# A change to a kernel

A Trainium2 kernel in raw Bass. Each change is traced through the code before it is run; then its result is given, and at the end why.

## The inputs

From the reference program:

~~~python
kernel_name = 'mk_gnn_preln_d2_gnn_r32_a006a5'
~~~

The reference program's inputs, by name, type and shape:

~~~text
x: float32 [3125, 64]
src: int32 [103125]
dst: int32 [103125]
edge_attr_32: float32 [103125, 32]
L0_gnn_W_att: float32 [4, 64, 64]
L0_gnn_a_src: float32 [4, 64]
L0_gnn_a_dst: float32 [4, 64]
L0_gnn_W_g: float32 [64, 64]
L0_gnn_b_g: float32 [64]
L0_gnn_W_w: float32 [128, 64]
L0_gnn_b_w: float32 [64]
L1_gnn_W1: float32 [5, 64, 128]
L1_gnn_b1: float32 [5, 128]
L1_gnn_W2: float32 [5, 128, 64]
L1_gnn_b2: float32 [5, 64]
L1_gnn_We1: float32 [5, 32, 64]
L1_gnn_be1: float32 [5, 64]
L1_gnn_We2: float32 [5, 64, 64]
L1_gnn_be2: float32 [5, 64]
L1_gnn_res_w: float32 [5]
L1_gnn_dot_scale: float32 [5]
L1_gnn_ln_g: float32 [5, 64]
L1_gnn_ln_b: float32 [5, 64]
~~~

## The kernel

This version passes the check below. Parts that the changes do not touch are left out, as marked.

~~~python
from contextlib import ExitStack
import numpy as np
import concourse.bass as bass
from concourse import mybir
from concourse.alu_op_type import AluOpType as ALU
ACT = mybir.ActivationFunctionType
AX = mybir.AxisListType
F32 = mybir.dt.float32
BF16 = mybir.dt.bfloat16
F16 = mybir.dt.float16
I32 = mybir.dt.int32
P = 128
N, F, E, ED = 3125, 64, 103125, 32
H, L = 4, 5
F2 = 2 * F
K = 8
SL = 4
T = -(-E // (P * K)) * K
EP = P * T
CH = T // K
LOOPS = CH // SL - 1
# ... lines 22 to 34 stand in the diff
W1R = F + H
W2R = 2 * F + 1
WH = F + 1
WG = F + H * WH
# ... lines 39 to 42 left out
LEAK = 0.1
EPS = 1e-5
C_W1 = 0
# ... lines 46 to 59 stand in the diff
    def done(self, ins):
        self.n += 1
        ins.then_inc(self.sem, 1)
        return self.n
    def wait(self, n):
        self.eng.wait_ge(self.sem, self.base + n)
    def then(self, ins):
        self.wait(self.done(ins))
def build(nc, x, src, dst, attr, W_att, a_src, a_dst, W_g, b_g, W_w, b_w, W1, b1, W2, b2, We1, be1, We2, be2,
          res_w, dot_scale, ln_g, ln_b, out):
    ctx = ExitStack()
    with ctx:
        def sb(name, shape, dt=F32):
            return ctx.enter_context(nc.sbuf_tensor(name, shape, dt))
        def sem(name):
            return ctx.enter_context(nc.semaphore(name))
# ... lines 76 to 82 stand in the diff
        tableh = dram("tableh", (N, F))
        rows1 = dram("rows1", (EP + 1, F))
        rows2 = dram("rows2", (EP + 1, WG))
# ... lines 86 to 88 left out
        src_i = sb("src_i", [P, T], I32)
        dst_i = sb("dst_i", [P, T], I32)
        dst_f = sb("dst_f", [P, T])
# ... lines 92 to 98 left out
        es_w = sb("es_w", [P, T, H])
        arena = sb("arena", [P, NJ * WG + 4 * K * WG])
# ... lines 101 to 104 left out
        sm_a = union[:, 0:T * H].rearrange("p (t h) -> p t h", h=H)
        sm_b = union[:, T * H:2 * T * H].rearrange("p (t h) -> p t h", h=H)
# ... lines 107 to 119 stand in the diff
        be_tmp = flat4[:, L * F:L * F + L * F // 2].bitcast(BF16).rearrange("p (l f) -> p l f", l=L)
        be_parts = sb("be_parts", [96, L, F], BF16)
# ... lines 122 to 126 left out
        attr_c = cross_flat[:, 4 * P:8 * P].rearrange("p (b d) -> p b d", b=2)
        gring = sb("gring", [P, SL * K * W2R])
        pack = es_w[:, :, :].rearrange("p t h -> p (t h)")[:, 0:L * CW].rearrange("p (l c) -> p l c", l=L)
        gather1 = gring[:, 0:SL * K * W1R].rearrange("p (s k w) -> p s k w", s=SL, k=K)
        gather2 = gring[:, :].rearrange("p (s k w) -> p s k w", s=SL, k=K)
        gatherg = gring[:, 0:SL * K * F].rearrange("p (s k w) -> p s k w", s=SL, k=K)
        stage = arena[:, NJ * WG:]
        msg2 = stage[:, 0:2 * K * WG].rearrange("p (b k w) -> p b k w", b=2, k=K)
        run2 = stage[:, 2 * K * WG:].rearrange("p (b k w) -> p b k w", b=2, k=K)
        t1 = stage[0:NQ, 0:NJ * W1R].rearrange("q (j w) -> q j w", w=W1R)
        t2 = stage[0:NQ, NJ * W1R:NJ * (W1R + W2R)].rearrange("q (j w) -> q j w", w=W2R)
        t_floats = NJ * (W1R + W2R)
# ... lines 139 to 159 stand in the diff
        run_t = by_lane[:, :].rearrange("p (b f k) -> p b f k", b=2, k=K)
# ... lines 161 to 167 left out
        ident = sb("ident", [P, P])
        below = sb("below", [P, P])
        above = sb("above", [P, P])
# ... lines 171 to 176 stand in the diff
        agg = sb("agg", [NQ, NJ, F])
# ... lines 178 to 192 left out
        pen_m = sb("pen_m", [P, 2, P])
# ... lines 194 to 209 left out
        psum = ctx.enter_context(nc.psum_tensor("psum", [P, 8, 512], F32))
# ... lines 211 to 238 left out
        cur_n_ready, cur_ready, z_sb = sem("cur_n_ready"), sem("cur_ready"), sem("z_sb")
# ... lines 240 to 251 stand in the diff
        src_in = [sem(f"src_in{b}") for b in range(2)]
# ... lines 253 to 258 left out
        def chunk_rows(rows, c, width):
            return rows[0:EP, :].rearrange("(p t) w -> p t w", p=P)[:, bass.ds(c * K, K), 0:width]
        def uses(s, n=SL):
# ... lines 262 to 267 stand in the diff
            return 5 * n + 2
# ... lines 269 to 276 left out
        def _(sp):
            sp.dma_start(xin[:, :, :], x.rearrange("(q j) f -> q j f", j=NJ)).then_inc(x_in, 16)
# ... lines 279 to 283 left out
            for to, of in ((src_i, src), (dst_i, dst)):
                sp.dma_start(to[0:P - 1, :], of[0:(P - 1) * T].rearrange("(p t) -> p t", p=P - 1))\
                    .then_inc(edges_in, 16)
                sp.dma_start(to[P - 1:P, 0:LAST], of[(P - 1) * T:E].rearrange("(p t) -> p t", p=1))\
                    .then_inc(edges_in, 16)
# ... lines 289 to 296 stand in the diff
            sp.wait_ge(consts_set, 2)
# ... lines 298 to 300 left out
            for rows, width in ((rows1, F), (rows2, WG), (rowsg, F)):
                sp.dma_start(rows[EP:EP + 1, :], zeros[0:1, 0:width]).then_inc(ed_zeroed, 16)
            pad = T - LAST
            rows = 13
# ... lines 305 to 307 left out
            sp.dma_start(attr_last[0:LAST, :], attr[(P - 1) * T:E, :]).then_inc(attr_padded, 16)
# ... lines 309 to 317 left out
            sp.dma_start(b2_rows[:, :, :], b2.partition_broadcast(NQ)).then_inc(weights_in, 16)
            sp.dma_start(lnp[:, :, 0:F], ln_g.partition_broadcast(NQ)).then_inc(weights_in, 16)
            sp.dma_start(lnp[:, :, F:2 * F], ln_b.partition_broadcast(NQ)).then_inc(weights_in, 16)
# ... lines 321 to 326 stand in the diff
                if c >= 2:
                    sp.wait_ge(at_ps, c - 1)
                most = attr[0:(P - 1) * T, :].rearrange("(p t) d -> p t d", p=P - 1)[:, c * K:(c + 1) * K, :]
# ... lines 330 to 333 left out
            sp.wait_ge(ed_zeroed, 96)
# ... lines 335 to 346 stand in the diff
                    sp.wait_ge(t2h_ready, 1)
# ... lines 348 to 351 left out
            for c in range(CH):
                sp.wait_ge(gat_steps, (c + 3) * K)
                sp.dma_start(chunk_rows(rows2, c, WG), run2[:, c % 2, :, :]).then_inc(rows2_out[c % 2], 16)
            sp.wait_ge(pack_zero, 1)
# ... lines 356 to 368 stand in the diff
                    sp.dma_start(to, of).then_inc(pack_in, 16)
            def load_edges(l, c):
# ... lines 371 to 386 stand in the diff
                sp.dma_start(chunk_rows(rowsg, c, F), run1[:, n % SL, :, :]).then_inc(rowsg_out[n % SL], 16)
            def store_table(l):
# ... lines 389 to 397 stand in the diff
            store_table(0)
            for l in range(L):
# ... lines 400 to 408 left out
            sp.dma_start(out.rearrange("(q j) f -> q j f", j=NJ), xin[:, :, :]).then_inc(out_done, 16)
            sp.wait_ge(out_done, 16)
        @block.gpsimd
        def _(pool):
            def settle():
                pool.sem_inc(passed[0], 1)
# ... lines 415 to 420 stand in the diff
            pool.memset(above[:, :], 1.0).then_inc(consts_set, 1)
            pool.wait_ge(consts_set, 4)
            pool.affine_select(out=ident[:, :], in_=ident[:, :], compare_op=ALU.not_equal, fill=1.0, base=0,
# ... lines 424 to 446 left out
            def gather_chunk(c, s, table, ring, ready, cols):
                for k in range(cols):
                    pool.indirect_dma_start(ring[:, s, k, :], None, table,
                                            bass.IndirectOffsetOnAxis(ap=src_i[:, c * K + k:c * K + k + 1], axis=0))\
                        .then_inc(ready[s], 16)
# ... lines 452 to 487 left out
            for b in range(2):
                pool.wait_ge(rows2_out[b], 16 * uses(b, 2))
            settle()
            gather_nodes(rows2, agg2, agg_in)
            pool.memset(pack, 0.0).then_inc(pack_zero, 1)
            pool.memset(mask_x[:, :, :, 0:1], 0.0).then_inc(mask_x_zero, 1)
            for l in range(L):
                pool.wait_ge(table_out, (l + 1) * (NG * 16))
                settle()
                for c in range(CH):
                    n = l * CH + c
# ... lines 499 to 505 stand in the diff
                gather_nodes(rowsg, agg, agg_in)
        def es_group(act, copy, g):
# ... lines 508 to 512 left out
            copy(t1[:, grp(g), F:F + H], scores[:, :, 0:H]).then_inc(es_sb, 1)
            copy(ed_sb[:, grp(g), :], scores[:, :, H:2 * H]).then_inc(es_sb, 1)
        @block.scalar
        def _(act):
            copy = nc.scalar.copy
            def settle():
                act.sem_inc(passed[2], 1)
# ... lines 520 to 526 left out
            copy(wattT[:, :, :], psum[0:F, 0, 0:H * F].rearrange("p (h i) -> p h i", h=H)).then_inc(v_Tsb, 1)
            act.wait_ge(v_ps, 1)
            copy(vvec[:, :], psum[0:F, 1, 0:2 * H]).then_inc(v_sb, 1)
# ... lines 530 to 554 stand in the diff
            act.wait_ge(w_arg, 1)
            nc.scalar.activation(es_w[:, :, :], es_w[:, :, :], ACT.Exp).then_inc(w_ready, 1)
            def messages(c, s, n):
# ... lines 558 to 565 left out
                copy(msg2[:, s % 2, :, 0:F], gather2[:, s, :, 0:F]).then_inc(hopcopy, 1)
# ... lines 567 to 572 left out
            for j in range(NJ + 1):
                if j < NJ:
                    act.wait_ge(aT_ps, j + 1)
                    copy(aT[:, j % 2, 0:2, :], psum[:, 5, 0:2 * P].rearrange("p (c q) -> p c q", c=2)[:, :, 0:NQ])
                    copy(aT[0:F, j % 2, 2, :], psum[0:F, 5, 2 * P:2 * P + NQ]).then_inc(aT_sb, 1)
                if j:
                    act.wait_ge(catT_ps, j)
                    nc.scalar.activation(catT[:, :], psum[:, 6, 0:NQ], ACT.Identity, scale=cat_s[:, 0:1],
                                         bias=cat_s[:, 1:2]).then_inc(catT_sb, 1)
                if j >= GJ and j % GJ == 3:
                    act.wait_ge(ln_var, NG + j // GJ)
                    ln_sqrt(j // GJ - 1).then_inc(ln_std, 1)
# ... lines 585 to 596 stand in the diff
                     .rearrange("p (k n) -> p k n", n=P)[:, :, 0:NQ]).then_inc(xT_sb, 1)
            def biased(l, g):
                act.wait_ge(y_ps, l * NG + (g + 1))
                y = psum[:, 2:4, :].rearrange("p b n -> p (b n)")[:, 0:GJ * P]\
# ... lines 601 to 617 stand in the diff
                        act.wait_ge(edge_steps, run_done(n - 2))
                    of = mask[:, c * K + 1:(c + 1) * K].unsqueeze(1).to_broadcast([P, F, K - 1])
                    copy(mask_x[:, n % 2, :, 1:K], of).then_inc(mask_set, 1)
                def by_rows(c):
                    n = l * CH + c
                    s = n % SL
                    act.wait_ge(edge_steps, run_done(n))
                    if n >= SL:
# ... lines 626 to 636 stand in the diff
                if more:
                    act.wait_ge(e_ready, l * CH + CH)
# ... lines 639 to 653 left out
            act.wait_ge(pack_in, N_PACK * 16)
# ... lines 655 to 671 left out
        def _(pe):
            mm = nc.tensor.matmul
            def settle():
                pe.sem_inc(passed[1], 1)
            pe.wait_ge(consts_set, N_CONSTS)
            pe.wait_ge(att_in, 48)
            for h in range(H):
                ins = nc.tensor.transpose(psum[0:F, 0, h * F:(h + 1) * F], watt[:, h, :], ident[0:F, 0:F])
            ins.then_inc(v_T, 1)
            pe.wait_ge(v_Tsb, 1)
            for a in range(2):
                for h in range(H):
                    ins = mm(psum[0:F, 1, a * H + h:a * H + h + 1], wattT[:, h, :], avec[:, a, h:h + 1],
                             start=True, stop=True)
            ins.then_inc(v_ps, 1)
            def transpose_group(x_tile, bank, signal):
                for k in range(GJ):
                    ins = nc.tensor.transpose(psum[0:F, bank + k // 4, (k % 4) * P:(k % 4) * P + NQ],
                                              x_tile[:, k, :], ident[0:NQ, 0:NQ])
                ins.then_inc(signal, 1)
            pe.wait_ge(h0_ready, 1)
            transpose_group(t1[:, grp(0), 0:F], 2, h0_T)
            pe.wait_ge(v_sb, 1)
# ... lines 695 to 702 stand in the diff
                for k in range(GJ):
                    ins = mm(psum[0:NQ, 1, 64 + k * 2 * H:64 + (k + 1) * 2 * H], hT[:, k, :], vvec[:, :],
                             start=True, stop=True)
                ins.then_inc(es_ps, 1)
# ... lines 707 to 710 left out
            for a in range(2):
                ins = mm(psum[:, 0, a * P:(a + 1) * P], ones[:, :], diag[:, a, :], start=True, stop=True)
            ins.then_inc(bc_ready, 1)
            degree = psum[0:NQ, 7, 0:NJ]
            mm(degree, zero16[:, :], zero16[:, 0:NJ], start=True, stop=False)
            def degrees(c, s):
                pe.wait_ge(hot_ready, c + 1)
                settle()
                for k in range(K):
                    ins = mm(degree, hot_q[:, s % 2, :, k], hot_j[:, s % 2, :, k], start=False, stop=False)
                ins.then_inc(hot_used, 1)
            def transpose_attr(c):
                b = c % 2
                pe.wait_ge(nat_in[b], 32 * (c // 2 + 1))
                if c >= 2:
                    pe.wait_ge(at_sb, c - 1)
                settle()
# ... lines 728 to 740 stand in the diff
                if j >= 2:
                    pe.wait_ge(cross_sb, j - 1)
                nc.tensor.transpose(psum[:, 2 + j % 2, 0:NQ], crossq[:, j, :], ident[0:NQ, 0:NQ]).then_inc(cross_T, 1)
            def tails_group(g, tail, ready, used, base):
# ... lines 745 to 747 left out
                for k in range(GJ):
                    ins = mm(psum[0:NQ, 4 + g % 3, k * F:(k + 1) * F], cross[:, g * GJ + k, :], tail,
                             start=True, stop=True)
                ins.then_inc(ready, 1)
# ... lines 752 to 772 left out
            for i in range(NJ + 2):
# ... lines 774 to 785 left out
                if i >= 2:
# ... lines 787 to 793 left out
                    ins = mm(o, catT[:, :], ww_sb[:, :], start=False, stop=True)
# ... lines 795 to 806 left out
            def node_mlp(l, tail):
# ... lines 808 to 812 left out
                for g in range(NG):
                    pe.wait_ge(xT_sb, l * NG + (g + 1))
                    settle()
                    for k in range(GJ):
                        ins = mm(psum[:, 2 + k // 4, (k % 4) * P:(k % 4) * P + NQ], cur_n[0:F, C_W1:C_W1 + F2], hT[:, k, :],
                                 start=True, stop=True)
                    ins.then_inc(y_ps, 1)
# ... lines 820 to 826 left out
                    settle()
                    for k in range(GJ):
# ... lines 829 to 845 stand in the diff
                    pe.wait_ge(hot_done, n // 2 + 1)
# ... lines 847 to 861 stand in the diff
                    mm(psum[:, 2 + b, :], ones16[:, :], cur_be[:, :].unsqueeze(1).to_broadcast([96, K, F]),
                       start=True, stop=False, skip_group_check=True)
# ... lines 864 to 882 stand in the diff
            def tail_g(l):
# ... lines 884 to 893 left out
        def _(dve):
            tt = nc.vector.tensor_tensor
            ts = nc.vector.tensor_scalar
            stt = nc.vector.scalar_tensor_tensor
# ... lines 898 to 903 left out
            def square_sum(st, n, g):
                st.wait(n)
                st.then(tt(sq[:, :, :], cen[:, g % 2, :, :], cen[:, g % 2, :, :], ALU.mult))
                nc.vector.tensor_reduce(st_var[:, g % 2, :], sq[:, :, :], AX.X, ALU.add).then_inc(ln_var, 1)
# ... lines 908 to 924 left out
            dve.wait_ge(x_in, 16)
# ... lines 926 to 933 stand in the diff
            st.done(nc.vector.memset(mask[:, 0:1], 0.0))
            st.done(nc.vector.memset(pen[:, T:T + 1], -BIG))
# ... lines 936 to 945 left out
            st.then(tt(r16[:, :], dst_f[:, :], d25[:, :], ALU.subtract))
            dve.wait_ge(consts_set, N_CONSTS)
# ... lines 948 to 955 stand in the diff
            def running_sums(to, c, rows, steps, n, between):
                prev = run1[:, (to - 1) % SL, K - 1, :]
                for k in range(K):
                    stt(run1[:, to, k, :], prev, mask[:, bass.ds(c * K + k, 1)], rows[:, k, :], ALU.mult, ALU.add)\
                        .then_inc(steps, 1)
# ... lines 961 to 966 stand in the diff
                    dve.wait_ge(rows1_out[s], 16 * (c // SL))
                def between(k):
                    if k == 0:
                        dve.wait_ge(hot_used, c + 1)
                        tt(hot_q[:, s % 2, :, :], q16[:, c * K:(c + 1) * K].unsqueeze(1).to_broadcast([P, NQ, K]),
                           qcol[:, :, :], ALU.is_equal)
# ... lines 973 to 978 stand in the diff
            be = Steps(dve, be_steps)
            be.then(nc.vector.tensor_copy(be_tmp[:, :, :], be_rows[:, :, :]))
# ... lines 981 to 986 left out
            for i in range(LOOPS):
                for s in range(SL):
# ... lines 989 to 994 stand in the diff
            dve.wait_ge(rowoff_ps, 1)
            st.then(nc.vector.tensor_copy(rowoff[:, :], psum[0:NQ, 4, 0:1]))
# ... lines 997 to 1000 left out
            ts(last_i[:, :], lastc, float(EP), None, ALU.add).then_inc(last_ready, 1)
# ... lines 1002 to 1011 left out
            st.done(tt(crossq, bounds, first.unsqueeze(2).to_broadcast([NQ, NJ, P]), ALU.is_gt))
# ... lines 1013 to 1018 stand in the diff
                                                     ALU.add, ALU.max))
# ... lines 1020 to 1106 left out
            def residual(g):
                dve.wait_ge(x1_ps, g + 1)
                tt(x1[:, grp(g), :], xin[:, grp(g), :], psum[0:NQ, 7, 0:GJ * F].rearrange("q (k f) -> q k f", f=F),
                   ALU.add).then_inc(x1_used, 1)
# ... lines 1111 to 1118 left out
            def one_hot(pair, j0, j1):
                b = pair % 2
# ... lines 1121 to 1127 stand in the diff
                dve.wait_ge(h_sb, l * NG + NG)
                st.then(nc.vector.tensor_copy(parts[:, :, 0, :], hsb[:, :, :]))
# ... lines 1130 to 1132 left out
            def leaky(l, g):
                dve.wait_ge(z_sb, l * NG + (g + 1))
                stt(yp[:, :, :], z[:, :, :], LEAK, z[:, :, :], ALU.mult, ALU.max).then_inc(y_sb, 1)
            def add_b2(l, g):
                dve.wait_ge(h_ps, l * NG + (g + 1))
                tt(hsb[:, grp(g), :], psum[0:NQ, 7, 0:GJ * F].rearrange("q (k f) -> q k f", f=F),
                   b2_rows[:, bass.ds(l, 1), :].to_broadcast([NQ, GJ, F]), ALU.add).then_inc(h_sb, 1)
            def edge_sums(l, gs):
# ... lines 1141 to 1143 left out
                def edge_chunk(c):
                    n = l * CH + c
                    s, b = n % SL, n % 2
                    def piece(i):
                        at = (1 - b) * PIECES + i
# ... lines 1149 to 1161 stand in the diff
                    dve.wait_ge(edge_steps, msg_done(n))
                    first = msgg[:, b, :, 0]
                    if c:
                        stt(first, run_t[:, 1 - b, :, K - 1], mask[:, c * K:c * K + 1], first, ALU.mult, ALU.add)\
                            .then_inc(edge_steps, 1)
                    else:
                        dve.sem_inc(edge_steps, 1)
                    piece(2)
                    dve.wait_ge(edge_steps, carry_done(n))
# ... lines 1171 to 1173 left out
                    for f in (0, F // 2):
                        half = slice(f, f + F // 2)
                        nc.vector.tensor_tensor_scan(run_t[:, b, half, :].rearrange("p f k -> p (f k)"),
                                                     mask_x[:, b, half, :].rearrange("p f k -> p (f k)"),
                                                     msgg[:, b, half, :].rearrange("p f k -> p (f k)"), 0.0, ALU.mult, ALU.add)\
                            .then_inc(edge_steps, 1)
# ... lines 1180 to 1245 left out
            node_norm(L - 1, gs, False)
            dve.wait_ge(x_ready, (L + 1) * NG)
# ... lines 1248 to 1254 stand in the diff
def kernel(x, src, dst, edge_attr_32, **weights):
# ... lines 1256 to 1263 left out
    for i, a in enumerate(ordered):
        a = np.ascontiguousarray(a)
        arrays[f"in_{i}_dram"] = a
        args.append(nc.dram_tensor(f"in_{i}_dram", a.shape, mybir.dt.from_np(a.dtype), kind="ExternalInput").ap())
# ... lines 1268 to 1270 left out
~~~

## The check

Each version is built for the chip and then run in the instruction-level simulator with its race detector on. The run must end, and the outputs must be finite and agree with the reference within bounds. A version can fail by a data race, a semaphore race, a deadlock, NaN or inf, wrong values, a read of memory that it has not written, or a refusal by the build. The simulator fills memory that was never written with NaN and refuses most reads of bytes that still belong to an earlier tile.

## Change 1, to the kernel above

~~~diff
--- before.py
+++ after.py
@@ -22,13 +22,16 @@
 FULL = LOOPS * SL
 LAST = E - (P - 1) * T
 ON_ACT = 4
-KPE = 2
-PE_COLS = CH * KPE
-KP = K - KPE
+KPE = (2, 3)
+KMAX = max(KPE)
+WIDE = sum(KPE) * P
+PE_COLS = CH * KMAX
 PIECES = 4
 NJ = 25
-HOT = 2 * NJ * 2 * KPE * P // 2
+NJA = 20
+HOT = 2 * NJA * WIDE // 2
 PAIRS = (5 * CH + 1) // 2
+ACT_RING = 5
 NQ = N // NJ
 GJ = 5
 NG = NJ // GJ
@@ -46,14 +49,10 @@
 C_W2 = C_W1 + F2
 C_B1 = C_W2 + F
 CN = C_B1 + 1
-C_E1 = 0
-C_E2 = C_E1 + 2 * P
-C_BE1 = C_E2 + P
-CE = C_BE1 + 1
+CE = P
 CW = CN + CE
-C_E2N = CE
-C_BE1N = C_E2N + P
-CP = C_BE1N + 1
+C_BE1 = 2 * P
+CE1 = C_BE1 + 1
 class Steps:
     def __init__(self, eng, sem, base=0):
         self.eng, self.sem, self.base, self.n = eng, sem, base, 0
@@ -76,7 +75,7 @@
         def dram(name, shape, dt=F32):
             return nc.dram_tensor(name, shape, dt, kind="Internal").ap()
         attr_last = dram("attr_last", (T, ED))
-        attr_t = dram("attr_t", (CH, P, 2 * P))
+        acts = dram("acts", (L, CH, P, 4 * P))
         pe_src = dram("pe_src", (PE_COLS, P), F16)
         table1 = dram("table1", (N, W1R))
         table2 = dram("table2", (N, W2R))
@@ -107,13 +106,13 @@
         d25 = union[:, 2 * T * H:2 * T * H + T]
         reached = union[:, 2 * T * H:2 * T * H + H * P].rearrange("p (h n) -> p h n", h=H)
         zeros = union[:, 0:T * H // 2]
-        hot = arena[0:NQ, 0:HOT].bitcast(BF16).rearrange("q (b j d n) -> q b j d n", b=2, j=NJ, d=2)
+        hot_a = arena[0:NQ, 0:HOT].bitcast(BF16).rearrange("q (b j n) -> q b j n", b=2, j=NJA)
         node_id = sb("node_id", [NQ, NJ])
-        src_row = dst_f[0:NQ, 0:2 * KPE * P].bitcast(F16).rearrange("q (b d n) -> q b d n", b=2, d=2)
+        src_row = dst_f[0:NQ, 0:WIDE].bitcast(F16).rearrange("q (b n) -> q b n", b=2)
         q16 = union[:, T * H:T * H + T // 2].bitcast(F16)
         r16 = union[:, T * H + T // 2:T * H + T].bitcast(F16)
         src_cols = sb("src_cols", [P, PE_COLS])
-        src_T = sb("src_T", [P, 2, P], F16)
+        src_T = sb("src_T", [P, 3, P], F16)
         diag4 = sb("diag4", [P, H, P])
         flat4 = diag4[0:96, :, :].rearrange("p h n -> p (h n)")
         be_rows = flat4[:, 0:L * F].rearrange("p (l f) -> p l f", l=L)
@@ -139,21 +138,24 @@
         after = 2 * K * WG
         highest = stage[:, after:after + T * H].rearrange("p (t h) -> p t h", h=H)
         from_right = gring[:, 0:T * H].rearrange("p (t h) -> p t h", h=H)
+        act_out_ring = stage[:, after:after + ACT_RING * 4 * P].rearrange("p (r n) -> p r n", r=ACT_RING)
+        be_leak = sb("be_leak", [P, L])
+        e1_at = after + T * H
+        e1 = stage[:, e1_at:e1_at + L * CE1].rearrange("p (l c) -> p l c", l=L)
+        assert ACT_RING * 4 * P <= T * H and e1_at + L * CE1 <= 4 * K * WG - WG
         used = [HOT - NJ * WG]
         def part(width):
             used[0] += width
             return stage[:, used[0] - width:used[0]]
         beyond = SL * K * F
-        attr_T = gring[:, beyond:beyond + SL * 2 * P].rearrange("p (s d) -> p s d", s=SL)
-        msgg = gring[:, beyond + SL * 2 * P:beyond + SL * 2 * P + 2 * K * F].rearrange("p (b f k) -> p b f k", b=2, k=K)
-        act_p = part(8 * P).rearrange("p (b n) -> p b n", b=2)
-        act_n = part(8 * P).rearrange("p (b n) -> p b n", b=2)
+        msgg = gring[:, beyond:beyond + 2 * K * F].rearrange("p (b f k) -> p b f k", b=2, k=K)
+        act_in = part(SL * 4 * P).rearrange("p (s n) -> p s n", s=SL)
         cat2 = gring[0:NQ, 0:2 * GJ * (H + 1) * F].rearrange("q (b k w) -> q b k w", b=2, k=GJ)
         aT = gring[:, 2 * GJ * (H + 1) * F:2 * GJ * (H + 1) * F + 6 * NQ].rearrange("p (b c q) -> p b c q", b=2, c=3)
         yp = part(GJ * NQ).rearrange("p (k n) -> p k n", k=GJ)
         z = part(GJ * NQ).rearrange("p (k n) -> p k n", k=GJ)
         cur_n = part(CN)
-        cur = part(CP)
+        cur = part(CE)
         hsb = part(NJ * F)[0:NQ, :].rearrange("q (j f) -> q j f", j=NJ)
         run1 = sb("run1", [P, SL, K, F])
         by_lane = sb("by_lane", [P, 2 * K * F])
@@ -171,6 +173,9 @@
         zero16 = sb("zero16", [P, NQ], BF16)
         ones = sb("ones", [P, P])
         xin = sb("xin", [NQ, NJ, F])
+        hot_b = (xin[:, :, :].rearrange("q j f -> q (j f)"),
+                 es_w[0:NQ, :, :].rearrange("p t h -> p (t h)")[:, L * CW:])
+        hot_b = [v[:, 0:(NJ - NJA) * WIDE // 2].bitcast(BF16).rearrange("q (j n) -> q j n", n=WIDE) for v in hot_b]
         x_nodes = sb("x_nodes", [NQ, 2 * NJ * F])
         x1 = x_nodes[:, 0:NJ * F].rearrange("q (j f) -> q j f", f=F)
         xg = x_nodes[:, NJ * F:].rearrange("q (j f) -> q j f", f=F)
@@ -240,12 +245,14 @@
         xT_ps, xT_sb, y_ps, y_sb, h_ps, h_sb, table_out = (sem(n) for n in (
             "xT_ps", "xT_sb", "y_ps", "y_sb", "h_ps", "h_sb", "table_out"))
         gg_ready = [sem(f"gg_ready{s}") for s in range(SL)]
-        attr_in = [sem(f"attr_in{s}") for s in range(SL)]
-        at_ps, at_sb, ye_ps, ye_sb, e_ready, edge_steps = (sem(n) for n in (
-            "at_ps", "at_sb", "ye_ps", "ye_sb", "e_ready", "edge_steps"))
+        act_ready = [sem(f"act_ready{s}") for s in range(SL)]
+        at_ps, at_sb, ya_ps, ya_sb, e_ready, edge_steps = (sem(n) for n in (
+            "at_ps", "at_sb", "ya_ps", "ya_sb", "e_ready", "edge_steps"))
+        e1_zero, e1_in, bc_used = sem("e1_zero"), sem("e1_in"), sem("bc_used")
+        be_leak_set, ya_z = sem("be_leak_set"), sem("ya_z")
         rowsg_out = [sem(f"rowsg_out{s}") for s in range(SL)]
         nat_in = [sem(f"nat_in{b}") for b in range(2)]
-        attr_out = [sem(f"attr_out{b}") for b in range(2)]
+        act_out = [sem(f"act_out{l}") for l in range(L)]
         mask_set, mask_x_zero, rows_ready = sem("mask_set"), sem("mask_x_zero"), sem("rows_ready")
         src_cols_set, src_T_ps, src_T_sb, pe_src_out = (sem(n) for n in (
             "src_cols_set", "src_T_ps", "src_T_sb", "pe_src_out"))
@@ -262,6 +269,12 @@
             return len(range(s, CH, n))
         def node_rows(table):
             return table.rearrange("(q j) w -> q j w", j=NJ)
+        def hot_at(pair, j):
+            b = pair % 2
+            return hot_a[:, b, j, :] if j < NJA else hot_b[b][:, j - NJA, :]
+        def found(n):
+            b = n % 2
+            return psum[:, 4 + b:6 + b, :].rearrange("p b n -> p (b n)").rearrange("p (m n) -> p m n", n=2 * P)[:, 0:KPE[b], 0:3 * F]
         def sum_done(n):
             return 5 * n + 1
         def msg_done(n):
@@ -289,8 +302,9 @@
             for g in range(NG):
                 if g == NG - 1:
                     sp.wait_ge(src_T_sb, 1)
-                    sp.dma_start(pe_src[0:P, :], src_T[:, 0, :]).then_inc(pe_src_out, 16)
-                    sp.dma_start(pe_src[P:, :], src_T[0:PE_COLS - P, 1, :]).then_inc(pe_src_out, 16)
+                    for i in range(3):
+                        rows = min(P, PE_COLS - i * P)
+                        sp.dma_start(pe_src[i * P:i * P + rows, :], src_T[0:rows, i, :]).then_inc(pe_src_out, 16)
                 sp.wait_ge(es_sb, 2 * g + 2)
                 sp.dma_start(node_rows(table1)[:, grp(g), :], t1[:, grp(g), :]).then_inc(t1_out, 16)
             sp.dma_start(node_rows(ed_nodes), ed_sb[:, :, :]).then_inc(ed_out, 16)
@@ -321,6 +335,17 @@
             with nc.allow_non_contiguous_dma(reason="one number per layer"):
                 sp.dma_start(lnp[:, :, 2 * F], dot_scale.partition_broadcast(NQ)).then_inc(weights_in, 16)
                 sp.dma_start(lnp[:, :, 2 * F + 1], res_w.partition_broadcast(NQ)).then_inc(weights_in, 16)
+            sp.wait_ge(e1_zero, 1)
+            with nc.allow_non_contiguous_dma(reason="bias vectors"):
+                for q in range(4):
+                    col = (q // 2) * P + (q % 2) * F
+                    sp.dma_start(e1[q * ED:(q + 1) * ED, :, col:col + F], We1.rearrange("l a d -> a l d")).then_inc(e1_in, 16)
+                for q in range(2):
+                    sp.dma_start(e1[q * F:(q + 1) * F, :, C_BE1], be1.rearrange("l d -> d l")).then_inc(e1_in, 16)
+            def store_acts(c):
+                for l in range(L):
+                    sp.wait_ge(ya_sb, c * L + l + 1)
+                    sp.dma_start(acts[l, c, :, :], act_out_ring[:, l, :]).then_inc(act_out[l], 16)
             def load_nat(c):
                 b = c % 2
                 to = attr_nat[:, b, :].rearrange("p (k d) -> p k d", d=ED)
@@ -335,12 +360,13 @@
             load_nat(0)
             load_nat(1)
             for c in range(CH):
-                sp.wait_ge(at_sb, c + 1)
-                sp.dma_start(attr_t[c, :, :], attr_c[:, c % 2, :]).then_inc(attr_out[c % 2], 16)
                 if c + 2 < CH:
                     load_nat(c + 2)
+                if c:
+                    store_acts(c - 1)
                 sp.wait_ge(hop_steps, (c + 1) * K)
                 sp.dma_start(chunk_rows(rows1, c, F), run1[:, c % SL, :, :]).then_inc(rows1_out[c % SL], 16)
+            store_acts(CH - 1)
             for g in range(NG):
                 sp.wait_ge(t2_ready, g + 1)
                 if g == 0:
@@ -356,13 +382,8 @@
             loads = [(pack[0:F, :, C_W1:C_W1 + F2], W1.rearrange("l d m -> d l m")),
                      (pack[:, :, C_W2:C_W2 + F], W2.rearrange("l m d -> m l d")),
                      (pack[:, :, C_B1], b1.rearrange("l m -> m l"))]
-            for q in range(4):
-                col = C_E1 + (q // 2) * P + (q % 2) * F
-                loads.append((pack[q * ED:(q + 1) * ED, :, CN + col:CN + col + F], We1.rearrange("l a d -> a l d")))
             for q in range(2):
-                col = C_E2 + q * F
-                loads.append((pack[q * F:(q + 1) * F, :, CN + col:CN + col + F], We2.rearrange("l d e -> d l e")))
-                loads.append((pack[q * F:(q + 1) * F, :, CN + C_BE1], be1.rearrange("l d -> d l")))
+                loads.append((pack[q * F:(q + 1) * F, :, CN + q * F:CN + (q + 1) * F], We2.rearrange("l d e -> d l e")))
             assert len(loads) == N_PACK
             with nc.allow_non_contiguous_dma(reason="bias vectors"):
                 for to, of in loads:
@@ -371,16 +392,16 @@
                 n = l * CH + c
                 s = n % SL
                 if n >= SL:
-                    sp.wait_ge(ye_ps, n - SL + 1)
-                sp.dma_start(attr_T[:, s, :], attr_t[c, :, :]).then_inc(attr_in[s], 16)
+                    sp.wait_ge(e_ready, n - SL + 1)
+                sp.dma_start(act_in[:, s, :], acts[l, c, :, :]).then_inc(act_ready[s], 16)
                 if n % 2 == 0:
                     if n >= SL:
                         sp.wait_ge(hot_done, n // 2 - 1)
                     for d in range(2):
-                        at = (n + d) % CH * KPE
-                        of = pe_src[at:at + KPE, :].rearrange("m e -> (m e)")
-                        sp.dma_start(src_row[:, n // 2 % 2, d, :], of.partition_broadcast(NQ))\
-                            .then_inc(src_in[n // 2 % 2], 16)
+                        at = (n + d) % CH * KMAX
+                        of = pe_src[at + KMAX - KPE[d]:at + KMAX, :].rearrange("m e -> (m e)")
+                        sp.dma_start(src_row[:, n // 2 % 2, d * KPE[0] * P:(d * KPE[0] + KPE[d]) * P],
+                                     of.partition_broadcast(NQ)).then_inc(src_in[n // 2 % 2], 16)
             def store_g(l, c):
                 n = l * CH + c
                 sp.wait_ge(rows_ready, n + 1)
@@ -389,9 +410,9 @@
                 for g in range(NG):
                     sp.wait_ge(h_sb, l * NG + (g + 1))
                     sp.dma_start(node_rows(tableh)[:, grp(g), :], hsb[:, grp(g), :]).then_inc(table_out, 16)
-            for b in range(2):
-                sp.wait_ge(attr_out[b], 16 * uses(b, 2))
-            sp.wait_ge(pe_src_out, 32)
+            for l in range(L):
+                sp.wait_ge(act_out[l], 16 * CH)
+            sp.wait_ge(pe_src_out, 48)
             sp.wait_ge(x_ready, NG)
             for c in range(SL):
                 load_edges(0, c)
@@ -415,6 +436,7 @@
             pool.memset(eps_f[:, :], F * F * EPS).then_inc(eps_set, 1)
             pool.memset(src_i[:, :], 0).then_inc(pads_set, 1)
             pool.memset(dst_i[:, :], 4095).then_inc(pads_set, 1)
+            pool.memset(e1[:, :, :], 0.0).then_inc(e1_zero, 1)
             pool.memset(ident[:, :], 0.0).then_inc(consts_set, 1)
             pool.memset(zeros[:, :], 0.0).then_inc(consts_set, 1)
             pool.memset(below[:, :], 1.0).then_inc(consts_set, 1)
@@ -499,7 +521,7 @@
                     if n >= SL:
                         pool.wait_ge(edge_steps, msg_done(n - SL))
                         settle()
-                    gather_chunk(c, n % SL, tableh, gatherg, gg_ready, KP)
+                    gather_chunk(c, n % SL, tableh, gatherg, gg_ready, K - KPE[n % 2])
                 for s in range(SL):
                     pool.wait_ge(rowsg_out[s], 16 * len(range(s, (l + 1) * CH, SL)))
                 settle()
@@ -530,25 +552,38 @@
             for g in range(NG):
                 if g == NG - 1:
                     act.wait_ge(src_T_ps, 1)
-                    copy(src_T[:, 0, :], psum[:, 6, 0:P])
-                    copy(src_T[0:PE_COLS - P, 1, :], psum[0:PE_COLS - P, 6, P:2 * P]).then_inc(src_T_sb, 1)
+                    copy(src_T[:, 0:2, :], psum[:, 6, 0:2 * P].rearrange("p (i e) -> p i e", i=2))
+                    copy(src_T[0:PE_COLS - 2 * P, 2, :], psum[0:PE_COLS - 2 * P, 6, 2 * P:3 * P]).then_inc(src_T_sb, 1)
                 es_group(act, copy, g)
             copy(t2[:, :, F:2 * F], t1[:, :, 0:F]).then_inc(t2h_ready, 1)
             act.wait_ge(weights_in, N_WEIGHTS * 16)
             act.wait_ge(consts_set, N_CONSTS)
             nc.scalar.activation(cat_s[0:F, 0:1], ident[0:F, 0:1], ACT.Copy, scale=0.0, bias=1.0 / H).then_inc(packed, 1)
             nc.scalar.activation(cat_s[F:P, 0:1], ident[F:P, 0:1], ACT.Copy, scale=0.0, bias=1.0).then_inc(packed, 1)
+            def leaked(c):
+                for l in range(L):
+                    i = c * L + l
+                    act.wait_ge(ya_ps, i + 1)
+                    if c:
+                        act.wait_ge(act_out[l], 16 * c)
+                        settle()
+                    nc.scalar.activation(act_out_ring[:, l, :], psum[:, i % 4, :], ACT.Identity, bias=be_leak[:, l:l + 1],
+                                         scale=LEAK).then_inc(ya_z, 1)
+            act.wait_ge(e1_in, 96)
+            nc.scalar.mul(be_leak[:, :], e1[:, :, C_BE1], LEAK).then_inc(be_leak_set, 1)
+            act.wait_ge(be_leak_set, 1)
             for c in range(CH):
                 b = c % 2
                 act.wait_ge(at_ps, c + 1)
                 if c >= 2:
-                    act.wait_ge(attr_out[b], 16 * (c // 2))
+                    act.wait_ge(ya_ps, (c - 1) * L)
                     settle()
                 copy(attr_c[:, b, :], psum[:, 4 + b, 0:2 * P]).then_inc(at_sb, 1)
+                if c:
+                    leaked(c - 1)
                 act.wait_ge(g1_ready[c % SL], 16 * K * (c // SL + 1))
                 copy(es_w[:, c * K:(c + 1) * K, :], gather1[:, c % SL, :, F:F + H]).then_inc(es_done, 1)
-            for b in range(2):
-                act.wait_ge(attr_out[b], 16 * uses(b, 2))
+            leaked(CH - 1)
             for j in range(NJ):
                 act.wait_ge(cross_T, j + 1)
                 copy(cross[:, j, :], psum[:, 2 + j % 2, 0:NQ]).then_inc(cross_sb, 1)
@@ -585,12 +620,8 @@
             def node_weights(l):
                 copy(cur_n[:, :], pack[:, bass.ds(l, 1), 0:CN].rearrange("p a c -> p (a c)")).then_inc(cur_n_ready, 1)
             def edge_weights(l):
-                copy(cur[:, 0:CE], pack[:, bass.ds(l, 1), CN:].rearrange("p a c -> p (a c)")).then_inc(cur_ready, 1)
+                copy(cur[:, :], pack[:, bass.ds(l, 1), CN:].rearrange("p a c -> p (a c)")).then_inc(cur_ready, 1)
                 copy(cur_be[:, :], be_parts[:, bass.ds(l, 1), :].rearrange("p a f -> p (a f)")).then_inc(cur_ready, 1)
-                act.wait_ge(cur_ready, l * 4 + 2)
-                nc.scalar.mul(cur[:, C_E2N:C_E2N + P], cur[:, C_E2:C_E2 + P], -LEAK).then_inc(cur_ready, 1)
-                nc.scalar.mul(cur[:, C_BE1N:C_BE1N + 1], cur[:, C_BE1:C_BE1 + 1], -1.0).then_inc(cur_ready, 1)
-                act.wait_ge(cur_ready, l * 4 + 4)
             def copy_xT(l, g):
                 act.wait_ge(xT_ps, l * NG + (g + 1))
                 copy(hT[:, :, :], psum[0:F, 0:2, :].rearrange("p b n -> p (b n)")[:, 0:GJ * P]
@@ -601,17 +632,6 @@
                     .rearrange("p (k n) -> p k n", n=P)[:, :, 0:NQ]
                 nc.scalar.activation(z[:, :, :], y, ACT.Identity, bias=cur_n[:, C_B1:C_B1 + 1]).then_inc(z_sb, 1)
             def edge_acts(l):
-                def relu_edges(c):
-                    n = l * CH + c
-                    b = n % 2
-                    act.wait_ge(ye_ps, n + 1)
-                    if n >= 2:
-                        act.wait_ge(e_ready, n - 1)
-                        settle()
-                    nc.scalar.activation(act_p[:, b, :], psum[:, b, :], ACT.Relu, bias=cur[:, C_BE1:C_BE1 + 1])\
-                        .then_inc(ye_sb, 1)
-                    nc.scalar.activation(act_n[:, b, :], psum[:, b, :], ACT.Relu, bias=cur[:, C_BE1N:C_BE1N + 1],
-                                         scale=-1.0).then_inc(ye_sb, 1)
                 def spread_mask(c):
                     n = l * CH + c
                     if n >= 2:
@@ -626,11 +646,9 @@
                         act.wait_ge(rowsg_out[s], 16 * (n // SL))
                         settle()
                     copy(run1[:, s, :, :], run_t[:, n % 2, :, :].rearrange("p f k -> p k f")).then_inc(rows_ready, 1)
-                relu_edges(0)
                 spread_mask(0)
                 for c in range(CH):
                     if c + 1 < CH:
-                        relu_edges(c + 1)
                         spread_mask(c + 1)
                     by_rows(c)
             def node_acts(l, more):
@@ -695,8 +713,10 @@
             for g in range(NG):
                 if g == NG - 1:
                     pe.wait_ge(src_cols_set, 1)
-                    nc.tensor.transpose(psum[:, 6, 0:P], src_cols[:, 0:P], ident[:, :])
-                    nc.tensor.transpose(psum[0:PE_COLS - P, 6, P:2 * P], src_cols[:, P:], ident[:, :]).then_inc(src_T_ps, 1)
+                    for i in range(3):
+                        rows = min(P, PE_COLS - i * P)
+                        ins = nc.tensor.transpose(psum[0:rows, 6, i * P:(i + 1) * P], src_cols[:, i * P:i * P + rows], ident[:, :])
+                    ins.then_inc(src_T_ps, 1)
                 pe.wait_ge(h0_Tsb, g + 1)
                 if g:
                     pe.wait_ge(es_sb, 2 * g)
@@ -728,13 +748,32 @@
                 for u in range(2):
                     ins = nc.tensor.transpose(psum[:, 4 + b, u * P:(u + 1) * P], attr_nat[:, b, u * P:(u + 1) * P], ident[:, :])
                 ins.then_inc(at_ps, 1)
+            def first_halves(c):
+                b = c % 2
+                pe.wait_ge(at_sb, c + 1)
+                settle()
+                for l in range(L):
+                    i = c * L + l
+                    if i >= 4:
+                        pe.wait_ge(ya_sb, i - 3)
+                        settle()
+                    for u in range(2):
+                        ins = mm(psum[:, i % 4, u * 2 * P:(u + 1) * 2 * P], e1[:, l, u * P:(u + 1) * P], attr_c[:, b, :],
+                                 start=True, stop=True)
+                    ins.then_inc(ya_ps, 1)
             pe.sem_inc(hot_used, 2)
+            pe.wait_ge(bc_used, 2)
+            pe.wait_ge(e1_in, 96)
             for c in range(CH):
                 transpose_attr(c)
+                if c:
+                    first_halves(c - 1)
                 degrees(c, c % SL)
+            first_halves(CH - 1)
             mm(degree, zero16[:, :], zero16[:, 0:NJ], start=False, stop=True).then_inc(deg_ready, 1)
             pe.wait_ge(rowtot, 1)
             pe.wait_ge(at_sb, CH)
+            pe.wait_ge(ya_sb, CH * L)
             mm(psum[0:NQ, 4, 0:1], above[0:NQ, 0:NQ], incl[:, NJ - 1:NJ], start=True, stop=True).then_inc(rowoff_ps, 1)
             pe.wait_ge(crossq_ready, 1)
             for j in range(NJ):
@@ -829,17 +868,6 @@
                         ins = mm(psum[0:NQ, 7, k * F:(k + 1) * F], yp[:, k, :], cur_n[:, C_W2:C_W2 + F], start=True, stop=True)
                     ins.then_inc(h_ps, 1)
             def edge_products(l):
-                def first_half(c):
-                    n = l * CH + c
-                    s, b = n % SL, n % 2
-                    pe.wait_ge(attr_in[s], 16 * (n // SL + 1))
-                    if n >= 2:
-                        pe.wait_ge(ye_sb, 2 * (n - 1))
-                    settle()
-                    for u in range(2):
-                        ins = mm(psum[:, b, u * 2 * P:(u + 1) * 2 * P], cur[:, C_E1 + u * P:C_E1 + (u + 1) * P],
-                                 attr_T[:, s, :], start=True, stop=True)
-                    ins.then_inc(ye_ps, 1)
                 def look_up(c):
                     n = l * CH + c
                     b = n % 2
@@ -847,15 +875,16 @@
                     if n >= 2:
                         pe.wait_ge(edge_steps, sum_done(n - 2))
                     settle()
-                    for m in range(KPE):
+                    for m in range(KPE[b]):
+                        at = (b * KPE[0] + m) * P
                         for j in range(NJ):
-                            ins = mm(psum[:, 4 + 3 * b, m * 3 * F:(m + 1) * 3 * F], hot[:, n // 2 % 2, j, b, m * P:(m + 1) * P],
+                            ins = mm(found(n)[:, m, :], hot_at(n // 2, j)[:, at:at + P],
                                      parts[:, j, :, :].rearrange("q a f -> q (a f)"), start=(j == 0), stop=(j == NJ - 1))
                     ins.then_inc(found_ps, 1)
                 def second_half(c):
                     n = l * CH + c
                     b = n % 2
-                    pe.wait_ge(ye_sb, (n + 1) * 2)
+                    pe.wait_ge(act_ready[n % SL], 16 * (n // SL + 1))
                     if n >= 2:
                         pe.wait_ge(edge_steps, msg_done(n - 2))
                     settle()
@@ -864,19 +893,14 @@
                     for u in range(4):
                         o = psum[:, 2 + b, u * P:(u + 1) * P]
                         at = ((u % 2) * 2 + u // 2) * P
-                        mm(o, act_p[:, b, at:at + P], cur[:, C_E2:C_E2 + P], start=False, stop=False, skip_group_check=True)
-                        ins = mm(o, act_n[:, b, at:at + P], cur[:, C_E2N:C_E2N + P], start=False,
-                                 stop=(u == 3), skip_group_check=True)
+                        ins = mm(o, act_in[:, n % SL, at:at + P], cur[:, :], start=False, stop=(u == 3), skip_group_check=True)
                     ins.then_inc(e_ready, 1)
-                pe.wait_ge(cur_ready, l * 4 + 4)
-                first_half(0)
+                pe.wait_ge(cur_ready, l * 2 + 2)
                 pe.wait_ge(parts_ready, l + 1)
                 settle()
                 for c in range(CH):
-                    if c + 1 < CH:
-                        first_half(c + 1)
+                    second_half(c)
                     look_up(c)
-                    second_half(c)
                 pe.wait_ge(rows_ready, (l + 1) * CH)
                 pe.wait_ge(edge_steps, run_done(l * CH + CH - 1))
                 settle()
@@ -926,8 +950,8 @@
             for g in range(NG + 1):
                 norm_relu(st, xin, g, t1, g, h0_ready)
             dve.wait_ge(edges_in, 64)
-            st.done(nc.vector.tensor_copy(src_cols[:, :].rearrange("p (c m) -> p c m", m=KPE),
-                                          src_i[:, :].rearrange("p (c k) -> p c k", k=K)[:, :, K - KPE:]))
+            st.done(nc.vector.tensor_copy(src_cols[:, :].rearrange("p (c m) -> p c m", m=KMAX),
+                                          src_i[:, :].rearrange("p (c k) -> p c k", k=K)[:, :, K - KMAX:]))
             dve.wait_ge(dve_steps, st.n)
             ts(src_cols[:, :], src_cols[:, :], float(MID), None, ALU.subtract).then_inc(src_cols_set, 1)
             st.then(nc.vector.tensor_copy(dst_f[:, :], dst_i[:, :]))
@@ -948,8 +972,9 @@
             ts(diag[:, 0, :], ident[:, :], dst_f[:, T - 1:T], None, ALU.mult)
             ts(diag[:, 1, :], ident[:, :], dst_f[:, 0:1], None, ALU.mult).then_inc(diag_ready, 1)
             dve.wait_ge(bc_ready, 1)
-            st.done(ts(pen_m[:, 0, :], psum[:, 0, 0:P], dst_f[:, 0:1], None, ALU.is_equal))
-            st.then(ts(pen_m[:, 1, :], psum[:, 0, P:2 * P], dst_f[:, T - 1:T], None, ALU.is_equal))
+            ts(pen_m[:, 0, :], psum[:, 0, 0:P], dst_f[:, 0:1], None, ALU.is_equal).then_inc(bc_used, 1)
+            ts(pen_m[:, 1, :], psum[:, 0, P:2 * P], dst_f[:, T - 1:T], None, ALU.is_equal).then_inc(bc_used, 1)
+            dve.wait_ge(bc_used, 2)
             st.done(tt(pen_m[:, 0, :], pen_m[:, 0, :], below[:, :], ALU.mult))
             st.then(tt(pen_m[:, 1, :], pen_m[:, 1, :], above[:, :], ALU.mult))
             st.then(ts(pen_m[:, :, :], pen_m[:, :, :], 1.0, BIG, ALU.subtract, ALU.mult))
@@ -961,6 +986,11 @@
                     prev = run1[:, to, k, :]
                     between(k)
                     dve.wait_ge(steps, n + (k + 1))
+            def leaky_edges(c, l):
+                i = c * L + l
+                dve.wait_ge(ya_z, i + 1)
+                stt(act_out_ring[:, l, :], psum[:, i % 4, :], e1[:, l, C_BE1:C_BE1 + 1], act_out_ring[:, l, :],
+                    ALU.add, ALU.max).then_inc(ya_sb, 1)
             def hop_chunk(c, s, n):
                 dve.wait_ge(g1_ready[s], n * (16 * K))
                 if c >= SL:
@@ -973,6 +1003,8 @@
                     if k == 1:
                         tt(hot_j[:, s % 2, :, :], r16[:, c * K:(c + 1) * K].unsqueeze(1).to_broadcast([P, NJ, K]),
                            jcol[:, :, :], ALU.is_equal).then_inc(hot_ready, 1)
+                    if c and 2 <= k < 2 + L:
+                        leaky_edges(c - 1, k - 2)
                 running_sums(s, c, gather1[:, s, :, 0:F], hop_steps, c * K, between)
             dve.wait_ge(ed_zeroed, 96)
             dve.wait_ge(weights_in, N_WEIGHTS * 16)
@@ -989,6 +1021,8 @@
                     hop_chunk(i * SL + s, s, i + 1)
             for c in range(FULL, CH):
                 hop_chunk(c, c % SL, c // SL + 1)
+            for l in range(L):
+                leaky_edges(CH - 1, l)
             dve.wait_ge(deg_ready, 1)
             st.then(nc.vector.tensor_copy(deg, psum[0:NQ, 7, 0:NJ]))
             nc.vector.tensor_tensor_scan(incl, ones[0:NQ, 0:NJ], deg, 0.0, ALU.mult, ALU.add).then_inc(rowtot, 1)
@@ -1013,6 +1047,8 @@
             st.then(tt(crossq2, bounds, last.unsqueeze(2).to_broadcast([NQ, NJ, P]), ALU.is_le))
             tt(crossq, crossq, crossq2, ALU.mult).then_inc(crossq_ready, 1)
             dve.wait_ge(es_done, CH)
+            for l in range(L):
+                dve.wait_ge(act_out[l], 16 * CH)
             for h in range(H):
                 st.done(nc.vector.tensor_tensor_scan(highest[:, :, h], pen[:, 0:T], es_w[:, :, h], 0.0, ALU.add, ALU.max))
                 st.done(nc.vector.tensor_tensor_scan(from_right[:, ::-1, h], pen[:, T:0:-1], es_w[:, ::-1, h], 0.0,
@@ -1121,7 +1157,7 @@
                 if j0 == 0:
                     dve.wait_ge(src_in[b], 32 * (pair // 2 + 1))
                 for j in range(j0, j1):
-                    ins = ts(hot[:, b, j, :, :], src_row[:, b, :, :], node_id[:, j:j + 1], None, ALU.is_equal)
+                    ins = ts(hot_at(pair, j), src_row[:, b, :], node_id[:, j:j + 1], None, ALU.is_equal)
                 if j1 == NJ:
                     ins.then_inc(hot_done, 1)
             def split_h(st, l):
@@ -1149,13 +1185,12 @@
                         if (n + 3) // 2 < PAIRS:
                             one_hot((n + 3) // 2, NJ * at // (2 * PIECES), NJ * (at + 1) // (2 * PIECES))
                     dve.wait_ge(found_ps, n + 1)
-                    nc.vector.tensor_reduce(gatherg[:, s, KP:, :], psum[:, 4 + 3 * b, 0:KPE * 3 * F]
-                                            .rearrange("p (m a f) -> p m f a", m=KPE, a=3), AX.X, ALU.add)\
-                        .then_inc(edge_steps, 1)
+                    nc.vector.tensor_reduce(gatherg[:, s, K - KPE[b]:, :], found(n).rearrange("p m (a f) -> p m f a", a=3),
+                                            AX.X, ALU.add).then_inc(edge_steps, 1)
                     piece(0)
                     dve.wait_ge(edge_steps, sum_done(n))
                     dve.wait_ge(e_ready, n + 1)
-                    dve.wait_ge(gg_ready[s], 16 * KP * (n // SL + 1))
+                    dve.wait_ge(gg_ready[s], 16 * (K - KPE[b]) * (n // SL + 1))
                     tt(msgg[:, b, :, :].rearrange("p f k -> p k f"), psum[:, 2 + b, :].rearrange("p (k f) -> p k f", f=F),
                        gatherg[:, s, :, :], ALU.mult).then_inc(edge_steps, 1)
                     piece(1)
@@ -1248,7 +1283,7 @@
             tt(xin[:, :, :], x1[:, :, :], xg[:, :, :], ALU.add).then_inc(out_ready, 1)
     return nc
 N_WEIGHTS = 4 + 1 + 4 + 4
-N_PACK = 3 + 4 + 4
+N_PACK = 3 + 2
 N_CONSTS = 19
 N_BE = 6
 N_GINE_STEPS = 2 + NG * (4 + 3) + 3
~~~

### Trace

1. The hunks in order.
   - Constants: `KPE=(2,3)`, `KMAX=3`, `WIDE=640`, `PE_COLS=303`, `NJA=20`; `CE=P`; separate `CE1=257`.
   - DRAM: `attr_t` becomes `acts`.
   - SBUF: `hot_a`, wider `src_row`, third slot of `src_T`, `act_out_ring`, `e1`, `be_leak`, `act_in`, moved `msgg`, `hot_b` in `xin` and `es_w`.
   - Semaphores: `act_ready`, `act_out`, `ya_ps`, `ya_z`, `ya_sb`, `e1_zero`, `e1_in`, `bc_used`, `be_leak_set`.
   - `found(n)`: banks 4, or 5 and 6.
   - SP: three `pe_src` stores, `e1` loads, `store_acts`, five pack loads, new `load_edges`.
   - Pool: `e1` memset, column count by parity.
   - ACT: `leaked`, smaller `edge_weights`, no `relu_edges`.
   - PE: three transposes, `first_halves` in banks 0 to 3, `second_half` before `look_up`.
   - DVE: `leaky_edges`, `bc_used`, reduction and one-hot shapes.

2. Sizes. T=808, CH=101, WG=324; `stage` has 10368 floats. `after`=5184. The ring takes 2560 of the 3232 floats of `highest`. `e1` is 8416 to 9701, below 10044. `HOT`=2·20·640/2=12800, as before. `part` starts at 4700: act_in 6748, yp 7373, z 7998, cur_n 8191, cur 8319, hsb 9919. All fit. New SBUF is about 680 bytes per partition.

3. Do the split one-hots fit? `hot_b` needs 5·640/2=1600 floats. `xin` has exactly 1600. `es_w` has 3232-1605=1627 after `pack`, with CW=321. The byte offset 1605·4 is element aligned. Fits.

4. Can `hot_b[0]` destroy a live `xin`? Its first write follows `src_in`, whose DMA SP issues after `x_ready` NG, hence after `residual` read xin. The final `tt(xin...)` comes after DVE waited for `found_ps` 505, so PE has read the last one-hot. Later uses of xin in left-out lines cannot be checked. `hot_b[1]` follows pack zeroing and the last message weights, and is disjoint from `pack`. Ordered on the printed lines.

5. Source rows. `src_cols` is 303 wide; transposes take 128, 128 and 47 columns into bank 6, columns 0:384. Copies fill slots 0:2 and rows 0:47 of slot 2. Three DMAs give 48, and the wait is 48. In `load_edges`, n is even: d=0 reads rows at+1:at+3 into 0:256; d=1 reads at:at+3 into 256:640. PE uses `(b*2+m)*P`: 0,128, then 256,384,512. Match. At n=504, d=1 wraps to chunk 0, in range.

6. Gather counts. Slot s=n%4 fixes parity, although CH is odd, since both sides use n. Slot 0 gets 6 DMAs per use and DVE waits 96·(n//4+1); slot 1 gets 5 and 80·(...). The reduction fills columns 6:8 or 5:8. Complete.

7. `found`: for b=0 both 192-column outputs lie in bank 4, at 0 and 256. For b=1 they are in bank 5 at 0 and 256 and bank 6 at 0. None crosses a bank. Does the second group's start harm the first? The first is closed by then, and a start clears bits rather than data, as the Trainium skill's PSUM page says. Reuse waits `sum_done(n-2)`. Tails use banks 4 to 6 only after the last `run_done`; the next look-up waits `parts_ready`, which needs the new h. No collision.

8. New first-half pipeline, banks i%4. i=0..3 start after `at_sb` 1, by which time ACT has finished its scores in bank 1; bank 0 is protected by `bc_used` 2. For i=4 PE waits `ya_sb` 1. `ya_sb` follows DVE's read, and DVE follows ACT's through `ya_z`, so ACT and DVE never read one bank together. At the end PE waits `ya_sb` 505 before cross transposes reuse banks 2 and 3.

9. Deadlock question, chunk c=1. PE transposes 1, runs `first_halves(0)`; its l=4 needs `ya_sb` 1. ACT copies attributes 1 after `at_ps` 2, then `leaked(0)`. DVE reaches k=2 of hop 1 after `hot_used` 2, already supplied by `sem_inc(...,2)`, and increments `ya_sb`. PE continues to `degrees(1)`, with `hot_ready` 2 given at k=1. For c=50: ACT waits `ya_ps` 245, which is `first_halves(48)`, issued at PE iteration 49. `leaked(49)` waits `act_out` 16·49, i.e. stores through chunk 48 at SP iteration 49; these need `ya_sb` 245 from hop 49. No later work is required. Last: `leaked(100)`, DVE's tail loop and `store_acts(100)` all follow `first_halves(100)`. No cycle.

10. Ring races. ACT overwrites slot l after its store completed; DVE updates after `ya_z`; SP stores after `ya_sb`. One outstanding store per `act_out[l]`, so increments cannot mix. DVE waits 1616 on each before `highest` covers the ring. `attr_c` is refilled after `ya_ps (c-1)*L`; `cross` overwrites it after ACT saw 505. Removed `attr_out` waits are replaced.

11. `e1`: Pool zeros, SP waits `e1_zero`, six DMAs give 96, PE and ACT wait 96, DVE is ordered through ACT's `ya_z`. `be_leak` has its own wait. Could another early tile overlap 8416:9701? The left-out alias lines decide that; printed users there are only `run2`, written later, whose last row the assertion spares.

12. Values. ACT writes 0.1·psum+0.1·be; DVE takes max(psum+be, that): the leaky value formerly made from two relus. The four blocks of e1 put k pairs in the same column order, and `at=((u%2)*2+u//2)*P` is unchanged. One product with block-diagonal We2 replaces two. Pack loads number five, so 80. The operand `e1[:, l, 256:257]` is [P,1] fp32, legal beside one PSUM input.

13. `act_in` is now filled by SP early, at stage 4700:6748. SP has waited every `act_out` and `x_ready` NG, after run2, highest and the ring. Reuse waits `e_ready n-3`; `act_ready[s]` reaches 16·(n//4+1) with one load outstanding. `cur` waits 2 per layer and is rewritten after the layer's last `e_ready`. PE order second_half(n), look_up(n) needs only DVE work of n-2 and the one-hot built during n-2 and earlier; DVE n needs `found_ps` and `e_ready` n+1. Runs on.

14. `bc_used` replaces two Steps increments; its wait of 2 precedes the in-place multiplies. Step counts are dynamic in printed lines.

15. Weighing: no printed access is left open. The riskiest is the ring shared by ACT, DVE, SP and later `highest`, closed by `act_out[l]` reaching 16·CH. Residual risk lies in unseen aliases of `stage`, `xin` and `dst_f`. The forecast is a pass.

Verdict before the run: it passes the check (chance of passing: 79 in 100).

### Result

The version passed the check. It also gave the right result on a Trainium2 chip.

## Why change 1 passed

A near version deadlocked:

~~~text
DeadlockException: Deadlock detected!
simulate(): machine quiescent with 17 timeline(s) still parked — deadlock:
  core 0 I-1611: parked on SemWait { wait: SyncWait { sync_type: semaphore, id: 209, ant_name: Some("ya_sb"), wait_mode: sem_ge_imm, wait_value: Some(501), wait_reg: None }, receive_overhead_ns: 0 }
  core 0 I-22791: parked on SemWait { wait: SyncWait { sync_type: semaphore, id: 208, ant_name: Some("ya_ps"), wait_mode: sem_ge_imm, wait_value: Some(505), wait_reg: None }, receive_overhead_ns: 4 }
[cut]
~~~

From that version to this one:

~~~diff
--- before.py
+++ after.py
@@ -1022,4 +1022,6 @@
             for c in range(FULL, CH):
                 hop_chunk(c, c % SL, c // SL + 1)
+            for l in range(L):
+                leaky_edges(CH - 1, l)
             dve.wait_ge(deg_ready, 1)
             st.then(nc.vector.tensor_copy(deg, psum[0:NQ, 7, 0:NJ]))
@@ -1045,6 +1047,4 @@
             st.then(tt(crossq2, bounds, last.unsqueeze(2).to_broadcast([NQ, NJ, P]), ALU.is_le))
             tt(crossq, crossq, crossq2, ALU.mult).then_inc(crossq_ready, 1)
-            for l in range(L):
-                leaky_edges(CH - 1, l)
             dve.wait_ge(es_done, CH)
             for l in range(L):
~~~

The tightest place is the last chunk, where `hop_chunk` has no successor to run its `leaky_edges`. `first_halves` has four banks, `i % 4`, for five layers. For c=100, `i` runs 500 to 504, and at 504 PE executes `pe.wait_ge(ya_sb, i - 3)`, which is 501. The 501st `ya_sb` increment is `leaky_edges(CH - 1, 0)`. PE can therefore finish `first_halves(CH - 1)`, and then signal `deg_ready`, only if DVE runs that call without waiting for `deg_ready`.

This version runs the loop directly before `dve.wait_ge(deg_ready, 1)`. Earlier waits are already met: `i`=503 needs 500, reached in the last hop.

The near version ran the loop after `crossq_ready`, hence behind `deg_ready`. DVE waits for PE and PE for DVE. The message fits this. One instruction is parked on `ya_sb` 501, which both PE at `i`=504 and SP at the start of `store_acts(CH - 1)` wait for. Its low number, in a program that writes the SP block first, makes it likely SP's. Another is parked on `ya_ps` 505, likely ACT's last `leaked`, which needs the matmuls PE could not issue. PE's own wait on `ya_sb` 501 and the DVE wait on `deg_ready` would then be in the cut part.

The deciding rule is from the code: an engine's stream does not pass its own unmet wait, and the awaited increment stood behind one.

The trace in hindsight. The forecast was right. Step 9 asked the deciding question but did not close it at the last chunk. Its words "DVE's tail loop and store_acts(100) all follow `first_halves(100)`" are false: `i`=504 inside `first_halves(100)` waits for `ya_sb` 501, which the tail loop's first call gives, so the two interleave. The place before `deg_ready` was never examined.

Step 11 is false in "printed users there are only `run2`": `hsb` covers stage 8319 to 9919, across `e1` at 8416 to 9701; it is written after `e1` was last used.

Steps 4 and 11 left doubts on omitted lines. The passing run shows no fault from them in the simulator, and the chip result was right.

To carry over. When a pipeline stage is delayed by one chunk and uses fewer banks than items per chunk, trace the drain of the last chunk. Check that the consumer's leftover work stands before any wait on a signal that the producer gives only after finishing that chunk.
